# A change to a kernel

A Trainium2 kernel in raw Bass. Each change is traced through the code before it is run; then its result is given, and at the end why.

## The inputs

From the reference program:

~~~python
kernel_name = 'mk_xattn_ffn_d1_seqx_r8_71bc03'
~~~

The reference program's inputs, by name, type and shape:

~~~text
x: float32 [16, 128, 128]
ctx_1024: float32 [16, 128, 128]
L0_xattn_Wq: float32 [8, 64]
L0_xattn_bq: float32 [64]
L0_xattn_Wk: float32 [8, 64]
L0_xattn_bk: float32 [64]
L0_xattn_Wv: float32 [8, 64]
L0_xattn_bv: float32 [64]
L0_xattn_Wo: float32 [1024, 128]
L0_xattn_bo: float32 [128]
L0_ffn_router_w: float32 [128, 8]
L0_ffn_wv: float32 [8, 128, 512]
L0_ffn_sv: float32 [8, 1, 512]
L0_ffn_w: float32 [8, 128, 512]
L0_ffn_s: float32 [8, 1, 512]
L0_ffn_w1: float32 [8, 512, 128]
L0_ffn_s1: float32 [8, 1, 128]
~~~

## The kernel

This version passes the check below. Parts that the changes do not touch are left out, as marked.

~~~python
import math
from contextlib import ExitStack
import concourse.bass as bass
from concourse import mybir
ALU = mybir.AluOpType
ACT = mybir.ActivationFunctionType
AX_X = mybir.AxisListType.X
F32 = mybir.dt.float32
I32 = mybir.dt.int32
U32 = mybir.dt.uint32
P = 128
NT = 16
G = 4
NG = NT // G
H = 16
HD = 8
# ... lines 17 to 29 left out
MID_G = NG - 1
MID = -(-(TOP * TOKENS * MID_G // NG - E * (P - 1)) // P)
# ... lines 32 to 47 left out
def xattn_moe_kernel(nc, x, ctx, Wq, bq, Wk, bk, Wv, bv, Wo, bo, router_w, wv, sv, w, s, w1, s1, out):
    stack = ExitStack()
    with stack:
        def sb(name, shape, dt=F32):
            return stack.enter_context(nc.sbuf_tensor(name, shape, dt))
        def sem(name):
            return stack.enter_context(nc.semaphore(name))
        bank = [stack.enter_context(nc.psum_tensor(f"bank{i}", [P, 512], F32)) for i in range(8)]
# ... lines 56 to 70 left out
        ident = sb("ident", [P, P])
        ones = sb("ones", [P, P])
        before = sb("before", [P, P])
        head_mask = sb("head_mask", [P, H])
# ... lines 75 to 88 left out
        qT_rep = sb("qT_rep", [DK, H, HD])
# ... lines 90 to 96 left out
        q_proj = sb("q_proj", [P, HD + 1, H])
# ... lines 98 to 102 left out
        ctx_ig = sb("ctx_ig", [P, NT, HD, H])
# ... lines 104 to 109 left out
        xnT = sb("xnT", [P, G, P])
        qk = sb("qk", [P, 2, HD, H * H])
        neg_max = sb("neg_max", [P, 2, H])
        scoresT = sb("scoresT", [P, 2, P])
# ... lines 114 to 120 stand in the diff
        mv2 = sb("mv2", [P, NT, 2])
        vtmp2 = sb("vtmp2", [P, G])
        centre2 = sb("centre2", [P, G])
        root_p = sb("root_p", [P, G])
# ... lines 125 to 197 left out
        ld_small, ld_wo, ld_bo, ld_router, ld_sv = (sem(n) for n in (
            "ld_small", "ld_wo", "ld_bo", "ld_router", "ld_sv"))
        ld_x = [sem(f"ld_x{g}") for g in range(NG)]
        ld_ctx = [sem(f"ld_ctx{g}") for g in range(NG)]
        ld_wv, ld_wg, ld_gs, ld_w1, ld_s1 = (sem(n) for n in ("ld_wv", "ld_wg", "ld_gs", "ld_w1", "ld_s1"))
        pool_set = sem("pool_set")
        setup_pe, setup_dve, setup_step = sem("setup_pe"), sem("setup_dve"), sem("setup_step")
        ln1_mv, ln1_rstd, ln1_shift = sem("ln1_mv"), sem("ln1_rstd"), sem("ln1_shift")
        ln1_eps, ln1_centre = sem("ln1_eps"), sem("ln1_centre")
        ln1_stats = sem("ln1_stats")
        ctx_turned = sem("ctx_turned")
        xn_ready, xnT_psum, xnT_ready = sem("xn_ready"), sem("xnT_psum"), sem("xnT_ready")
        q_psum, qk_ready = sem("q_psum"), sem("qk_ready")
        sT_psum, sT_ready = sem("sT_psum"), sem("sT_ready")
        s_psum, max_ready, s_shifted = sem("s_psum"), sem("max_ready"), sem("s_shifted")
        p_ready, sum_ready, inv_ready = (sem(n) for n in ("p_ready", "sum_ready", "inv_ready"))
# ... lines 214 to 220 stand in the diff
            sem(n) for n in ("mv2_ready", "eps2_ready", "rstd2_ready", "centre2_ready", "shift2_ready"))
        xn2_ready, carry_ready, meta_ready = sem("xn2_ready"), sem("carry_ready"), sem("meta_ready")
        rows_ready, xn2T_psum, xn2T_ready, logits_psum = (
            sem(n) for n in ("rows_ready", "xn2T_psum", "xn2T_ready", "logits_psum"))
        logits_shifted, logits_exp, picked_ready, gates_ready, rank_psum, pos_ready = (
            sem(n) for n in ("logits_shifted", "logits_exp", "picked_ready", "gates_ready", "rank_psum", "pos_ready"))
        route_step = sem("route_step")
        scattered = [[sem(f"scattered{g}_{b}") for b in range(2)] for g in range(NG)]
        counts_psum, counts_read, table_step, early_ready, mid_ready, table_ready, spared = (
            sem(n) for n in ("counts_psum", "counts_read", "table_step", "early_ready", "mid_ready", "table_ready", "spared"))
        pool_table, left_ready = sem("pool_table"), sem("left_ready")
        prefilled = [sem(f"prefilled{g}") for g in range(NG)]
        xs_loaded = [sem(f"xs_loaded{b}") for b in range(XB)]
        y_sent = [sem(f"y_sent{b}") for b in range(XB)]
        xsT_psum, xsT_ready, gate_psum, val_psum = (
            sem(n) for n in ("xsT_psum", "xsT_ready", "gate_psum", "val_psum"))
        g_tile_ready, v_tile_ready = sem("g_tile_ready"), sem("v_tile_ready")
        act_ready, hid_ready, y_psum, yo_ready = (sem(n) for n in ("act_ready", "hid_ready", "y_psum", "yo_ready"))
# ... lines 239 to 241 left out
        got_rows = [sem(f"got_rows{n}") for n in range(len(CHUNKS))]
        pair_sum, fin_ready, stored = sem("pair_sum"), sem("fin_ready"), sem("stored")
        cleared, tokens_set, token_step, whose_ready, kept_psum = (
            sem(n) for n in ("cleared", "tokens_set", "token_step", "whose_ready", "kept_psum"))
        POOL_SET, EPS_SET = 17, 8
        SHARES = {3: 4, 4: 4, 6: 6, 7: 4, 8: 4, 10: 6, 11: 4}
        assert sum(SHARES.values()) == E * FC
        AHEAD = 2
        POOL_KEYS = 11
        NORM, LOGITS, PLACES = 6, 7, 8
# ... lines 252 to 258 stand in the diff
            t = g * G + (AHEAD + j - lag)
            if isinstance(t, int) and not 0 <= t < NT:
                return None
            return t, (AHEAD + j - lag) % 2
        def quarter_of(j, lag):
            return (AHEAD + j - lag) % G
        def q_bank(b):
            return bank[1 + 4 * b]
        def group_at(g, j, lag):
            if (AHEAD + j - lag) % G:
                return None
            n = g + (AHEAD + j - lag) // G
            return None if isinstance(n, int) and not 0 <= n < NG else (n,)
# ... lines 272 to 277 left out
        def second_on(t):
            return not isinstance(t, int) or t >= 2
        def first_on(t):
            return not isinstance(t, int) or t >= 1
# ... lines 282 to 284 left out
        def values(eng, t, b, g0, g1):
            many = g1 - g0
            keys = ctx_sb[:, t, :].rearrange("p (g i) -> p g i", g=H)
            return eng.tensor_tensor(pv[:, b, g0:g1, :, :],
                                     probs[:, b, :, g0:g1].rearrange("p h g -> p g h").unsqueeze(3).to_broadcast([P, many, H, HD]),
                                     keys[:, g0:g1, :].unsqueeze(2).to_broadcast([P, many, H, HD]), ALU.mult)
# ... lines 291 to 319 left out
        def experts_of(eng, table, at, many):
            table(eng.tensor_tensor_scan(tile_end[:, :], ones[:, 0:E], n_tiles[:, :], 0.0, ALU.mult, ALU.add))
            table(eng.tensor_tensor(passed[:, 0:many, :], tile_no[:, 0:many, :],
                                    tile_end[:, :].unsqueeze(1).to_broadcast([P, many, E]), ALU.is_ge))
# ... lines 324 to 326 left out
        def jumps_of(eng, table, at, many):
            table(eng.tensor_tensor(jumps[:, 0:many, :], passed[:, 0:many, :],
                                    jump[:, :].unsqueeze(1).to_broadcast([P, many, E]), ALU.mult))
# ... lines 330 to 335 left out
        twice = lambda w: w.unsqueeze(1).to_broadcast([w.shape[0], 2, DK])
        SMALL = ((q9[0:HD, :], Wq), (k9[0:HD, :], Wk), (q9[HD:HD + 1, :], bq.unsqueeze(0)),
                 (v9[0:HD, :].rearrange("p (a v) -> p a v", a=2), twice(Wv)), (k9[HD:HD + 1, :], bk.unsqueeze(0)),
                 (v9[HD:HD + 1, :].rearrange("p (a v) -> p a v", a=2), twice(bv.unsqueeze(0))))
        out_rows = out.rearrange("t p d -> p t d")
        with nc.Block() as block:
            @block.sync
            def _(sp):
# ... lines 344 to 368 left out
                for n in range(NG):
                    rows = blocks[:, n * G * P:(n + 1) * G * P, :].rearrange("e (p r) w -> p e (r w)", p=P)
                    sp.dma_start(rows, pad_rows[:, :, :].rearrange("p r w -> p (r w)").unsqueeze(1).to_broadcast([P, E, G * ROWW])).then_inc(
# ... lines 372 to 380 left out
                for g in range(EARLY_G, MID_G):
# ... lines 382 to 388 left out
                for g in range(MID_G, NG):
# ... lines 390 to 411 left out
            def _(pool):
# ... lines 413 to 418 left out
                built(pool.memset(ident[:, :], 0.0))
                built(pool.affine_select(out=ident[:, :], in_=ident[:, :], compare_op=ALU.not_equal, fill=1.0,
                                         base=0, pattern=[[-1, P]], channel_multiplier=1))
                built(pool.memset(head_mask[:, :], SCALE))
                built(pool.affine_select(out=head_mask[:, :], in_=head_mask[:, :], compare_op=ALU.is_ge, fill=0.0,
                                         base=0, pattern=[[-HD, H]], channel_multiplier=1))
                built(pool.affine_select(out=head_mask[:, :], in_=head_mask[:, :], compare_op=ALU.is_ge, fill=0.0,
                                         base=HD - 1, pattern=[[HD, H]], channel_multiplier=-1))
# ... lines 427 to 463 left out
                def second_rstd(n, first=0, end=G, done=None):
                    done = n + 1 if done is None else done
                    at, of = slice(n * G + first, n * G + end), slice(first, end)
                    pool.wait_ge(mean2_ready, n * G + end)
                    pool.tensor_tensor(centre2[:, of], mv2[:, at, 0], root_p[:, of], ALU.mult).then_inc(centre2_ready, 1)
                    pool.wait_ge(mv2_ready, n * G + end)
                    pool.tensor_tensor(vtmp2[:, of], mv2[:, at, 1], eps[:, of], ALU.add).then_inc(eps2_ready, 1)
                    pool.wait_ge(eps2_ready, done)
                    pool.tensor_tensor(rstd2[:, of], vtmp2[:, of], minus_half[:, of], ALU.pow).then_inc(rstd2_ready, 1)
                    pool.wait_ge(rstd2_ready, done)
                    pool.wait_ge(centre2_ready, done)
                    pool.tensor_tensor(shift2[:, of], centre2[:, of], rstd2[:, of], ALU.mult).then_inc(shift2_ready, 1)
                def step(g, j):
                    a = tile_at(g, j, 1)
                    if a and a[0] < POOL_TILES:
                        t, b = a
                        if t % G == 0:
                            pool.wait_ge(ld_ctx[t // G], 16)
                        pool.wait_ge(p_ready, t + 1)
# ... lines 483 to 489 stand in the diff
                        if a := group_at(g, j, lag):
                            to_send = sends(a[0])
                            if lag in to_send:
                                scatters(a[0], max([0] + [to_send[m] for m in to_send if m < lag]), to_send[lag])
                def scatters(n, first, end):
                    if first == 0:
                        pool.wait_ge(prefilled[n], 16)
                        pool.wait_ge(rows_ready, (n + 2) * TOP)
                        pool.wait_ge(meta_ready, (n + 1) * 2)
                        pool.wait_ge(pos_ready, n + 2)
                    rows, pos = rows_of[set_of(n)], pos_of[set_of(n)]
                    for m in range(first, end):
                        if n == EARLY_G and m and m % 2 == 0:
                            for half in scattered[n]:
                                pool.wait_ge(half, 16 * (m // 2))
                        if n >= MID_G and m >= 2:
                            pool.wait_ge(scattered[n][m % 2], 16 * (m // 2))
                        pool.indirect_dma_start(
                            out=routed[:, :],
                            out_offset=bass.IndirectOffsetOnAxis(ap=pos[:, m % TOP, m // TOP:m // TOP + 1], axis=0),
                            in_=rows[:, m // TOP, m % TOP, :], in_offset=None,
                            bounds_check=last_row).then_inc(scattered[n][m % 2], 16)
# ... lines 512 to 523 left out
                    else:
                        table(pool.tensor_tensor(early[:, 0:E], early_end[:, 1:], early_end[:, 0:E], ALU.subtract))
                        table(pool.tensor_scalar(jump_left[:, :], early[:, 1:E + 1], float(P), float(REGION), ALU.mult, ALU.add))
                    pool.tensor_scalar(left_no[:, :], tile_no[:, 0:LEFT, 0], early[:, 0:1], None,
                                       ALU.add).then_inc(left_ready, 1)
# ... lines 529 to 539 stand in the diff
                def owners(n):
                    c = (SENT + n) % XB
                    pool.wait_ge(xs_loaded[c], 16 * ((SENT + n) // XB + 1))
                    pool.tensor_copy(kept_dest[:, n:n + 1], xs_i[:, c, P:P + 1]).then_inc(token_step, 1)
                    pool.wait_ge(token_step, 2 * n + 1)
# ... lines 545 to 565 left out
            def _(act):
# ... lines 567 to 573 left out
                act.dma_start(out_bias[HD:HD + 1, :], bo.unsqueeze(0)).then_inc(ld_bo, 16)
                act.dma_start(sv_rows[:, :], sv.rearrange("e a (c p) -> (e a c) p", p=P)).then_inc(ld_sv, 16)
                act.dma_start(router[:, :], router_w).then_inc(ld_router, 16)
                def turn(g):
                    at = slice(g * G, g * G + G)
                    act.wait_ge(ld_ctx[g], 16)
                    nc.scalar.copy(ctx_ig[:, at, :, :],
                                   ctx_sb[:, at, :].rearrange("p t (h i) -> p t i h", h=H)).then_inc(ctx_turned, 1)
# ... lines 582 to 589 stand in the diff
                        t, b = a
                        act.wait_ge(sT_psum, t + 1)
                        if first_on(t):
                            act.wait_ge(s_psum, t)
                        nc.scalar.copy(scoresT[:, :, :].rearrange("p c t -> p (c t)"),
                                       bank[2][:, 0:2 * P]).then_inc(sT_ready, 1)
# ... lines 596 to 624 stand in the diff
                    if now == min(SHARES):
                        act.wait_ge(ld_w1, 16)
                        act.wait_ge(sv_ready, 1)
                    first = sum(SHARES[n] for n in SHARES if n < now)
# ... lines 629 to 631 left out
                def first_normed(t):
                    if t % G == 0:
                        act.wait_ge(ln1_shift, t // G + 1)
                    if second_on(t):
# ... lines 636 to 641 stand in the diff
                        act.wait_ge(zT_ready, t - 1)
                    nc.scalar.copy(invT[:, t % 2, :], bank[0][:, P:2 * P]).then_inc(invT_ready, 1)
                def residual(t):
                    act.wait_ge(o_psum, t + 1)
                    nc.scalar.activation(x_sb[:, t, :], bank[4][:, P:2 * P], ACT.Copy,
                                         accum_out=sum2[:, t:t + 1]).then_inc(x2_ready, 1)
# ... lines 648 to 655 left out
                def gates_in(n):
                    rows, gates = rows_of[set_of(n)], gates_of[set_of(n)]
                    act.wait_ge(gates_ready, n + 1)
                    nc.scalar.copy(rows[:, :, :, P + 1], gates[:, :, :]).then_inc(meta_ready, 1)
                def exponentials(t):
                    act.wait_ge(s_shifted, t + 1)
                    if second_on(t):
                        act.wait_ge(pv_pool, t - 1)
# ... lines 664 to 673 left out
                def turned(n):
                    act.wait_ge(xn2T_psum, n + 2)
                    act.wait_ge(logits_psum, n + 1)
                    nc.scalar.copy(xn2T[:, :, :].rearrange("p t n -> p (t n)"), bank[6][:, :]).then_inc(xn2T_ready, 1)
                def rows_but_gates(n):
# ... lines 679 to 683 left out
                    for k in range(TOP):
                        nc.scalar.copy(rows[:, :, k, 0:P], xn2[:, :, :]).then_inc(rows_ready, 1)
                    nc.scalar.copy(rows_i[:, :, :, P], dest[:, bass.ds(n * G, G), :]).then_inc(meta_ready, 1)
                def logits_exponentials(n):
                    act.wait_ge(logits_shifted, n + 1)
                    nc.scalar.activation(r3[:, :, :], r2[:, :, :], ACT.Exp).then_inc(logits_exp, 1)
                def value_weights(t, c):
# ... lines 691 to 698 left out
                    if second_on(t):
                        act.wait_ge(val_psum, t - 1)
                    nc.scalar.copy(v_tile[:, c % 2, :], v_sb[:, bass.ds(at, F)]).then_inc(v_tile_ready, 1)
                def rows_turned(t, c):
                    act.wait_ge(xsT_psum, t + 1)
                    nc.scalar.copy(xsT[:, c % 2, :], bank[0][:, 0:P]).then_inc(xsT_ready, 1)
                def gelu(t, c):
                    act.wait_ge(gate_psum, t + 1)
                    if second_on(t):
# ... lines 708 to 712 left out
                        value_weights(*a[:2])
                        rows_turned(*a[:2])
                    if a := ffn_tile(i, k, 1, (1,)):
                        gelu(*a[:2])
# ... lines 717 to 744 stand in the diff
                normed(NG - 1, 0, G - 1, NG)
                rows_turned(3, 3)
                value_weights(3, 3)
                gelu(2, 2)
# ... lines 749 to 753 left out
                logits_exponentials(NG - 1)
                load_gelu()
# ... lines 756 to 762 left out
                gates_in(NG - 1)
# ... lines 764 to 768 left out
            def _(pe):
                pe.sem_inc(logits_psum, 1)
                pe.sem_inc(xn2T_psum, 1)
                def keep_warm(many, at=bank[7]):
                    for _ in range(many):
                        nc.tensor.matmul(at[:, 0:P], ident[:, :], ident[:, :], start=True, stop=True)
                pe.wait_ge(pool_set, 2)
                keep_warm(9)
                pe.wait_ge(ld_small, 16 * len(SMALL))
                nc.tensor.transpose(bank[0][0:DK, 0:HD + 1], q9[:, :], ident[0:HD + 1, 0:HD + 1])
                nc.tensor.transpose(bank[0][0:DK, 16:17 + HD], k9[:, :], ident[0:HD + 1, 0:HD + 1])
                nc.tensor.transpose(bank[0][:, 32:33 + HD], v9[:, :], ident[0:HD + 1, 0:HD + 1]).then_inc(setup_pe, 1)
                keep_warm(6)
# ... lines 782 to 785 left out
                keep_warm(4)
                pe.wait_ge(setup_dve, 2)
                def value_product():
                    pe.wait_ge(ld_sv, 16)
                    nc.tensor.transpose(bank[6][:, 0:E * FC], sv_rows[:, :], ident[0:E * FC, 0:E * FC])
# ... lines 791 to 796 left out
                def value_turned():
                    pe.wait_ge(setup_dve, 4)
                    nc.tensor.transpose(bank[7][:, 0:P], o_projT[:, :], ident[:, :])
                    nc.tensor.transpose(bank[7][0:HD, P:2 * P], out_biasT[:, :], ident[:, :]).then_inc(setup_pe, 1)
                def step(g, j):
                    t_now = g * G + j
                    if a := tile_at(g, j, -1):
                        t, b = a
                        pe.wait_ge(xnT_ready, t + 1)
                        if second_on(t):
                            pe.wait_ge(qk_ready, t - 1)
                        elif t == 0:
                            pe.wait_ge(setup_dve, 3)
                        nc.tensor.matmul(q_bank(b)[:, 0:P], xnT[:, quarter_of(j, -1), :],
                                         q_proj[:, 0:HD, :].rearrange("p i h -> p (i h)"),
# ... lines 812 to 825 stand in the diff
                            pe.wait_ge(sT_ready, t)
                        pe.wait_ge(qk_ready, t + 1)
                        for c in range(2):
                            part = bank[2][:, c * P:(c + 1) * P]
                            for i in range(HD):
# ... lines 831 to 842 stand in the diff
                            pe.wait_ge(s_shifted, t)
                        nc.tensor.matmul(bank[3][:, 0:H * H], xnT[:, quarter_of(j, 0), :],
                                         q_proj[:, HD, :].unsqueeze(2).to_broadcast([P, H, H]), start=True, stop=False)
                    if a := tile_at(g, j, 0):
                        t, b = a
                        pe.wait_ge(sT_ready, t + 1)
                        for c in range(2):
                            mm = nc.tensor.matmul(bank[3][:, c * P:(c + 1) * P], scoresT[:, c, :], ident[:, :],
                                                  start=False, stop=(c == 1), is_transpose=True)
                        mm.then_inc(s_psum, 1)
                    if a := tile_at(g, j, 2):
                        value_sum(a[0])
                    if a := group_at(g, j, LOGITS):
                        second_turn(a[0])
                    if t_now == EARLY_TABLE:
                        counts(EARLY_G)
                    if isinstance(g, int) and (g, j) == (-1, 3):
# ... lines 860 to 876 stand in the diff
                    if first_on(t):
                        pe.wait_ge(x2_ready, t)
                    for key in range(H):
                        if t == NT - 1 and key == H // 2:
                            pe.wait_ge(pv_dve, NT + 1)
                        mm = nc.tensor.matmul(bank[4][:, 0:P], pv[:, t % 2, key, :, :].rearrange("p h i -> p (h i)"), ident[:, :],
                                              start=(key == 0), stop=(key == H - 1), is_transpose=True)
                    mm.then_inc(zT_psum, 1)
                def output_sum(t):
                    pe.wait_ge(zT_ready, t + 1)
                    o = bank[4][:, P:2 * P]
                    nc.tensor.matmul(o, zT[:, t % 2, :], o_proj[:, :], start=True, stop=False)
                    nc.tensor.matmul(o, bias_col[:, :].to_broadcast([P, P]), ident[:, :], start=False, stop=False,
                                     is_transpose=True)
                    nc.tensor.matmul(o, ident[:, :], x_sb[:, t, :], start=False, stop=True).then_inc(o_psum, 1)
                def second_turn(n):
                    pe.wait_ge(xn2T_ready, n + 1)
                    for m in range(G):
                        pe.wait_ge(xn2_ready, n * G + (m + 1))
                        mm = nc.tensor.transpose(bank[6][:, m * P:m * P + P], xn2[:, m, :], ident[:, :])
                    mm.then_inc(xn2T_psum, 1)
                def router_product(n):
                    pe.wait_ge(xn2T_ready, n + 2)
                    pe.wait_ge(pos_ready, n + 1)
                    if n >= EARLY_G:
                        pe.wait_ge(counts_read, n - EARLY_G + 1)
                    for m in range(G):
                        mm = nc.tensor.matmul(bank[7][:, m * E:m * E + E], xn2T[:, m, :], router[:, :],
                                              start=True, stop=True)
                    mm.then_inc(logits_psum, 1)
                def places(n):
                    pe.wait_ge(picked_ready, n + 1)
                    rank = bank[7][:, 64:64 + G * E]
                    nc.tensor.matmul(rank, before[:, :], picked_at(n), start=True, stop=False)
                    nc.tensor.matmul(rank, ones[:, :], runs[:, :, 0:G].rearrange("p e t -> p t e"),
                                     start=False, stop=True).then_inc(rank_psum, 1)
                def counts(groups):
                    pe.wait_ge(carry_ready, groups)
                    pe.wait_ge(pos_ready, groups + 1)
                    if groups == NG:
                        nc.tensor.matmul(bank[7][:, 128:128 + LEVELS * E], ones[:, :],
                                         runs[:, :, 0:G + 1:G // (LEVELS - 1)].rearrange("p e t -> p t e"),
                                         start=True, stop=True).then_inc(counts_psum, 1)
                    else:
                        nc.tensor.matmul(bank[7][:, 128:128 + E], ones[:, :], carry_at(groups), start=True, stop=True).then_inc(counts_psum, 1)
# ... lines 922 to 926 left out
                def turn_rows(t, c, r):
                    pe.wait_ge(xs_loaded[c % XB], uses(r, c) * 16)
                    if first_on(t):
                        pe.wait_ge(xsT_ready, t)
                    else:
                        pe.wait_ge(invT_ready, NT)
                    nc.tensor.transpose(bank[0][:, 0:P], xs[:, c % XB, 0:P], ident[:, :]).then_inc(xsT_psum, 1)
                def products(t, c, ahead=True, halves=(0, 1)):
# ... lines 935 to 937 left out
                    if second_on(t):
# ... lines 939 to 951 left out
                def down(t, c):
# ... lines 953 to 958 left out
                    elif second_on(t):
# ... lines 960 to 966 left out
                def ffn(i, k):
                    if a := ffn_tile(i, k, 2, (2,)):
                        turn_rows(*a)
                    if a := ffn_tile(i, k, 1, (1,)):
                        products(*a[:2], ahead=k + 1 < XB)
                    if a := ffn_tile(i, k, 0, (0,)):
# ... lines 973 to 992 stand in the diff
                down(1, 1)
                turn_rows(4, 4, 0)
                second_turn(NG - 1)
                products(3, 3)
                router_product(NG - 1)
                down(2, 2)
                turn_rows(5, 5, 0)
                products(4, 4)
                down(3, 3)
                turn_rows(6, 6, 0)
                products(5, 5)
                places(NG - 1)
                down(4, 4)
                ffn_steps(pe, ffn, 4, {5: lambda: counts(NG)})
                nc.tensor.matmul(bank[7][:, 0:LAST * P], ident[:, :], x_sb[:, DONE[-2]:, :].rearrange("p t d -> p (t d)"),
# ... lines 1008 to 1016 left out
            def _(dve):
# ... lines 1018 to 1040 left out
                small(v.tensor_copy(qT_rep[:, :, :], bank[0][0:DK, 0:HD].unsqueeze(1).to_broadcast([DK, H, HD])))
                small(v.tensor_reduce(wq_sum[:, :], bank[0][0:DK, 0:HD], AX_X, ALU.add))
                small(v.tensor_scalar(bq_rep[:, :], bank[0][0:DK, HD:HD + 1].to_broadcast([DK, P]), wq_sum[:, 0:1], None,
# ... lines 1044 to 1054 left out
                small(v.tensor_tensor(q_proj[:, :, :], bank[1][:, 0:HD + 1].unsqueeze(2).to_broadcast([P, HD + 1, H]),
                                      head_mask[:, :].unsqueeze(1).to_broadcast([P, HD + 1, H]), ALU.mult))
                v.scalar_tensor_tensor(q_proj[:, :, :], bank[1][:, 16:17 + HD].unsqueeze(2).to_broadcast([P, HD + 1, H]),
# ... lines 1058 to 1072 left out
                def step(g, j):
                    if a := tile_at(g, j, 0):
                        t, b = a
                        if isinstance(t, int) and t in (0, G):
                            dve.wait_ge(ctx_turned, 1 if t == 0 else NG)
                        dve.wait_ge(q_psum, t + 1)
                        if second_on(t):
                            dve.wait_ge(sT_psum, t - 1)
                        v.tensor_tensor(qk[:, b, :, :].rearrange("p i (h g) -> p i h g", h=H),
# ... lines 1082 to 1089 stand in the diff
                            for n in range(2, NG):
                                statistics(n)
# ... lines 1092 to 1097 stand in the diff
                        sums(a[0])
                    if a := tile_at(g, j, 1):
                        value_share(a[0], first_key(a[0]))
                    if a := group_at(g, j, PLACES):
                        choices(a[0])
                    if g * G + j == EARLY_TABLE + 1:
                        early_counts()
                def maximum(t):
                    b = t % 2
                    dve.wait_ge(s_psum, t + 1)
                    scores = bank[3][:, 0:H * H].rearrange("p (h g) -> p h g", h=H)
                    v.tensor_reduce(neg_max[:, b, :], scores, AX_X, ALU.max, negate=True).then_inc(max_ready, 1)
                    dve.wait_ge(max_ready, t + 1)
                    if second_on(t):
                        dve.wait_ge(p_ready, t - 1)
                    v.tensor_tensor(shifted[:, b, :, :], scores,
                                    neg_max[:, b, :].unsqueeze(2).to_broadcast([P, H, H]), ALU.add).then_inc(s_shifted, 1)
                def value_share(t, first, end=H):
                    dve.wait_ge(p_ready, t + 1)
                    if second_on(t):
                        dve.wait_ge(zT_psum, t - 1)
                    values(v, t, t % 2, first, end).then_inc(pv_dve, 1)
                def sums(t):
                    b = t % 2
                    dve.wait_ge(p_ready, t + 1)
# ... lines 1123 to 1130 stand in the diff
                        v.tensor_copy(bias_col[:, :], bank[6][:, 64:65])
                    dve.wait_ge(zT_psum, t + 1)
                    dve.wait_ge(invT_ready, t + 1)
                    if second_on(t):
                        dve.wait_ge(o_psum, t - 1)
                    v.tensor_tensor(zT[:, t % 2, :], bank[4][:, 0:P], invT[:, t % 2, :], ALU.mult).then_inc(zT_ready, 1)
                def wide(x):
                    return x.unsqueeze(2).to_broadcast
                def choices(n):
                    maxima(n)
                    ranked(n)
                def maxima(n):
                    logits = bank[7][:, 0:G * E].rearrange("p (t e) -> p t e", t=G)
                    dve.wait_ge(logits_psum, n + 2)
                    v.memset(pause_dve[:, 1:2], 0.0)
                    for m in range(G):
                        v.max(top8[:, m, :], logits[:, m, :]).then_inc(route_step, 1)
                    dve.wait_ge(route_step, n * CHAIN + 4)
                    v.tensor_copy(best, top8[:, :, 0]).then_inc(route_step, 1)
                    v.tensor_tensor(r2[:, :, 0:E], logits, wide(top8[:, :, 0])([P, G, E]), ALU.subtract)
                    dve.wait_ge(route_step, n * CHAIN + 5)
                    v.tensor_tensor(r2[:, :, E:], top8[:, :, 0:TOP], wide(best)([P, G, TOP]),
                                    ALU.subtract).then_inc(logits_shifted, 1)
                def ranked(n):
                    logits = bank[7][:, 0:G * E].rearrange("p (t e) -> p t e", t=G)
                    for m in range(G):
                        v.max_index(order[:, m, :], top8[:, m, :], logits[:, m, :]).then_inc(route_step, 1)
                    dve.wait_ge(route_step, n * CHAIN + 9)
                    v.tensor_tensor(pick[:, :, :, :], expert_col.unsqueeze(1).to_broadcast([P, TOP, G, E]),
                                    order[:, :, 0:TOP].rearrange("p t k -> p k t").unsqueeze(3).to_broadcast([P, TOP, G, E]),
                                    ALU.is_equal).then_inc(route_step, 1)
                    dve.wait_ge(route_step, n * CHAIN + 10)
                    v.tensor_reduce(picked_at(n), pick[:, :, :, :].rearrange("p k t e -> p t e k"),
                                    AX_X, ALU.add).then_inc(route_step, 1)
                    dve.wait_ge(route_step, n * CHAIN + 11)
                    v.tensor_tensor_scan(runs[:, :, :].rearrange("p e t -> p (e t)"),
                                         keep[:, :, :].rearrange("p e t -> p (e t)"),
                                         picked_of[n % 2][:, :, :].rearrange("p e t -> p (e t)"),
                                         0.0, ALU.mult, ALU.add).then_inc(picked_ready, 1)
                    v.tensor_reduce(carry_at(n + 1), picked_of[n % 2][:, :, :], AX_X, ALU.add).then_inc(carry_ready, 1)
                def positions(n):
# ... lines 1172 to 1178 left out
                    v.tensor_tensor(slot_of[:, :, :, :], pick[:, :, :, :],
                                    rank.unsqueeze(1).to_broadcast([P, TOP, G, E]), ALU.mult).then_inc(route_step, 1)
                    dve.wait_ge(route_step, n * CHAIN + 12)
                    v.reciprocal(r_inv, r_sum).then_inc(route_step, 1)
# ... lines 1183 to 1195 left out
                def early_counts():
                    dve.wait_ge(counts_psum, 1)
                    v.tensor_tensor(over[:, :, 0:most], in_bank.unsqueeze(2).to_broadcast([P, E, most]),
# ... lines 1199 to 1209 left out
                def mid_table():
                    dve.wait_ge(counts_psum, 2)
                    dve.wait_ge(left_ready, 1)
                    v.tensor_tensor(over[:, :, 0:MID_G * G], in_bank.unsqueeze(2).to_broadcast([P, E, MID_G * G]),
                                    tile_edges[:, :, 1:MID_G * G + 1], ALU.is_ge).then_inc(counts_read, 1)
                    dve.wait_ge(counts_read, 2)
                    table(v.tensor_reduce(n_tiles[:, :], over[:, :, 0:MID_G * G], AX_X, ALU.add))
# ... lines 1217 to 1225 left out
                def late_ends():
                    dve.wait_ge(counts_psum, 3)
                    dve.wait_ge(left_ready, 2)
                    table(v.tensor_tensor(over2[:, :, :, :].rearrange("p a e t -> p (a e) t"),
                                          bank[7][:, 128:128 + LEVELS * E].unsqueeze(2).to_broadcast([P, LEVELS * E, NT]),
                                          tile_edges[:, :, :].unsqueeze(1).to_broadcast([P, LEVELS, E, NT]), ALU.is_gt))
# ... lines 1232 to 1238 left out
                def late_passed():
                    table(v.tensor_tensor(passed2[:, :, :], tile_no[:, 0:LEFT, 0].unsqueeze(2).to_broadcast([P, LEFT, LEVELS * E]),
                                          tile_end2[:, :].unsqueeze(1).to_broadcast([P, LEFT, LEVELS * E]), ALU.is_ge))
# ... lines 1242 to 1246 left out
                def late_offsets():
                    table(v.tensor_tensor(jumps2[:, :, :], passed2[:, :, :],
                                          flat(jump2[:, :, :]).unsqueeze(1).to_broadcast([P, LEFT, LEVELS * E]), ALU.mult))
# ... lines 1250 to 1255 left out
                def gate_weights(t, c):
# ... lines 1257 to 1261 left out
                    if second_on(t):
# ... lines 1263 to 1265 left out
                def hidden(t, c):
                    dve.wait_ge(val_psum, t + 1)
                    dve.wait_ge(act_ready, t + 1)
                    if second_on(t):
                        dve.wait_ge(y_psum, t - 1)
                    v.tensor_tensor(hid[:, c % 2, :], bank[3 + c % 2][:, :], act_sb[:, c % 2, :],
                                    ALU.mult).then_inc(hid_ready, 1)
# ... lines 1273 to 1279 left out
                def ffn(i, k):
                    if a := ffn_tile(i, k, 2, (2,)):
                        gate_weights(*a[:2])
                    if a := ffn_tile(i, k, 1, (1,)):
                        hidden(*a[:2])
                    if a := ffn_tile(i, k, 0, (0,)):
                        gated(*a[:2])
                for t in STEADY:
                    step(t // G, t % G)
# ... lines 1289 to 1306 stand in the diff
                gate_weights(3, 3)
                hidden(2, 2)
                gated(1, 1)
                gate_weights(4, 4)
                hidden(3, 3)
                maxima(NG - 1)
                gated(2, 2)
                gate_weights(5, 5)
                ranked(NG - 1)
                gate_weights(6, 6)
                hidden(4, 4)
                gated(3, 3)
                positions(NG - 1)
                hidden(5, 5)
# ... lines 1321 to 1361 left out
~~~

## The check

Each version is built for the chip and then run in the instruction-level simulator with its race detector on. The run must end, and the outputs must be finite and agree with the reference within bounds. A version can fail by a data race, a semaphore race, a deadlock, NaN or inf, wrong values, a read of memory that it has not written, or a refusal by the build. The simulator fills memory that was never written with NaN and refuses most reads of bytes that still belong to an earlier tile.

## Change 1, to the kernel above

~~~diff
--- before.py
+++ after.py
@@ -114,7 +114,8 @@
         shifted = sb("shifted", [P, 2, H, H])
         probs = sb("probs", [P, 2, H, H])
         rowsum = sb("rowsum", [P, 2, H])
-        rowinv = sb("rowinv", [P, 2, H, HD])
+        rowinv = sb("rowinv", [P, 2, H])
+        inv_wide = sb("inv_wide", [P, 2, P])
         pv = sb("pv", [P, 2, H, H, HD])
         zT = sb("zT", [P, 2, P])
         invT = sb("invT", [P, 2, P])
@@ -214,7 +215,7 @@
         pv_pool, pv_dve = sem("pv_pool"), sem("pv_dve")
         zT_psum, zT_ready, o_psum, x2_ready = (sem(n) for n in ("zT_psum", "zT_ready", "o_psum", "x2_ready"))
         sv_ready, bias_psum = sem("sv_ready"), sem("bias_psum")
-        inv_psum, invT_ready = sem("inv_psum"), sem("invT_ready")
+        wide_ready, inv_psum, invT_ready = sem("wide_ready"), sem("inv_psum"), sem("invT_ready")
         w1_scaled = sem("w1_scaled")
         mean2_ready = sem("mean2_ready")
         mv2_ready, eps2_ready, rstd2_ready, centre2_ready, shift2_ready = (
@@ -252,7 +253,9 @@
         EARLY_TABLE = EARLY_G * G + 3
         POOL_TILES = NT - 1
         def first_key(t):
-            return POOL_KEYS if t < POOL_TILES else 0
+            if t >= POOL_TILES:
+                return 0
+            return POOL_KEYS if t < PLACES - 1 else POOL_KEYS - 2
         def sends(n):
             return {9: 2, 10: 3, 11: 5, 12: G * TOP} if n < EARLY_G - 1 else {9: 2, 11: G * TOP}
         def tile_at(g, j, lag):
@@ -483,7 +486,7 @@
                         pool.wait_ge(pv_dve, t + 1)
                         if second_on(t):
                             pool.wait_ge(zT_psum, t - 1)
-                        values(pool, t, b, 0, POOL_KEYS).then_inc(pv_pool, 1)
+                        values(pool, t, b, 0, first_key(t)).then_inc(pv_pool, 1)
                     if a := group_at(g, j, NORM):
                         second_rstd(a[0])
                     for lag in range(PLACES + 1, PLACES + 1 + G):
@@ -529,11 +532,10 @@
                 for t in STEADY:
                     step(t // G, t % G)
                 left_table(False)
+                second_rstd(NG - 1, 0, G - 1, NG)
                 scatters(NG - 2, 0, 2)
-                second_rstd(NG - 1, 0, G - 1, NG)
-                scatters(NG - 2, 2, 4)
                 second_rstd(NG - 1, G - 1, G, NG + 1)
-                scatters(NG - 2, 4, 6)
+                scatters(NG - 2, 2, 6)
                 left_table(True)
                 scatters(NG - 2, 6, G * TOP)
                 scatters(NG - 1, 0, G * TOP)
@@ -582,8 +584,20 @@
                 def load_gelu():
                     nc.scalar.activation(pause_act[:, :], eps[:, 0:1], ACT.Gelu_apprx_tanh)
                 def step(g, j):
+                    if a := tile_at(g, j, -2):
+                        t, b = a
+                        act.wait_ge(xnT_psum, t + 1)
+                        if t >= G + 1:
+                            act.wait_ge(inv_psum, t - G)
+                        if t >= G:
+                            act.wait_ge(s_psum, t - (G - 1))
+                        nc.scalar.copy(xnT[:, quarter_of(j, -2), :], bank[0][:, 0:P]).then_inc(xnT_ready, 1)
+                    if a := tile_at(g, j, 3):
+                        inverse_turned(a[0])
                     if a := tile_at(g, j, 1):
                         exponentials(a[0])
+                    if a := tile_at(g, j, 2):
+                        inverse_wide(a[0])
                     if a := group_at(g, j, PLACES):
                         turned(a[0])
                     if a := tile_at(g, j, 0):
@@ -596,29 +610,22 @@
                     for n, turns in enumerate(((-1, 0), (-1, 3), (0, 0), (0, 1))):
                         if (g, j) == turns:
                             turn(n)
+                    if a := tile_at(g, j, 3):
+                        residual(a[0])
                     if a := group_at(g, j, LOGITS):
                         normed(a[0], 0, G // 2)
                     if a := tile_at(g, j, 3):
-                        residual(a[0])
                         second_mean(a[0])
                         second_squares(a[0])
                     if a := group_at(g, j, LOGITS):
                         normed(a[0], G // 2)
-                    if a := tile_at(g, j, 2):
-                        inverse_turned(a[0])
+                    if a := tile_at(g, j, -3):
+                        first_normed(a[0])
                     if a := group_at(g, j, PLACES):
                         logits_exponentials(a[0])
                         rows_but_gates(a[0])
-                    if a := tile_at(g, j, -2):
-                        t, b = a
-                        act.wait_ge(xnT_psum, t + 1)
-                        if t >= G:
-                            act.wait_ge(s_psum, t - (G - 1))
-                        nc.scalar.copy(xnT[:, quarter_of(j, -2), :], bank[0][:, 0:P]).then_inc(xnT_ready, 1)
                     if g * G + j in SHARES:
                         value_scales(g * G + j)
-                    if a := tile_at(g, j, -3):
-                        first_normed(a[0])
                     if a := group_at(g, j, PLACES + 1):
                         gates_in(a[0])
                 def value_scales(now):
@@ -636,6 +643,12 @@
                         act.wait_ge(xnT_psum, t - 1)
                     nc.scalar.activation(xn[:, t % 2, :], x_sb[:, t, :], ACT.Identity, scale=rstd[:, t:t + 1],
                                          bias=shift[:, t:t + 1]).then_inc(xn_ready, 1)
+                def inverse_wide(t):
+                    act.wait_ge(inv_ready, t + 1)
+                    if second_on(t):
+                        act.wait_ge(inv_psum, t - 1)
+                    nc.scalar.copy(inv_wide[:, t % 2, :].rearrange("p (h i) -> p h i", h=H),
+                                   rowinv[:, t % 2, :].unsqueeze(2).to_broadcast([P, H, HD])).then_inc(wide_ready, 1)
                 def inverse_turned(t):
                     act.wait_ge(inv_psum, t + 1)
                     if second_on(t):
@@ -717,28 +730,31 @@
                 first_normed(0)
                 for t in STEADY:
                     step(t // G, t % G)
+                inverse_turned(NT - 3)
                 exponentials(NT - 1)
+                inverse_wide(NT - 2)
                 turned(NG - 2)
                 residual(NT - 3)
+                inverse_wide(NT - 1)
+                inverse_turned(NT - 2)
                 second_mean(NT - 3)
                 second_squares(NT - 3)
-                inverse_turned(NT - 2)
+                logits_exponentials(NG - 2)
+                inverse_turned(NT - 1)
                 rows_but_gates(NG - 2)
-                logits_exponentials(NG - 2)
                 residual(NT - 2)
                 second_mean(NT - 2)
                 second_squares(NT - 2)
-                inverse_turned(NT - 1)
+                load_gelu()
                 value_weights(0, 0)
-                load_gelu()
-                gates_in(NG - 2)
                 rows_turned(0, 0)
-                residual(NT - 1)
                 rows_turned(1, 1)
                 value_weights(1, 1)
+                residual(NT - 1)
                 gelu(0, 0)
                 second_mean(NT - 1)
                 second_squares(NT - 1)
+                gates_in(NG - 2)
                 rows_turned(2, 2)
                 value_weights(2, 2)
                 gelu(1, 1)
@@ -812,14 +828,20 @@
                                          start=True, stop=True).then_inc(q_psum, 1)
                     if isinstance(g, int) and (g, j) == (-1, AHEAD):
                         value_product()
+                    if a := group_at(g, j, PLACES + 1):
+                        places(a[0])
                     if a := tile_at(g, j, -2):
                         t, b = a
+                        if t >= 6:
+                            pe.wait_ge(invT_ready, t - 5)
                         pe.wait_ge(xn_ready, t + 1)
                         if first_on(t):
                             pe.wait_ge(xnT_ready, t)
                         nc.tensor.transpose(bank[0][:, 0:P], xn[:, b, :], ident[:, :]).then_inc(xnT_psum, 1)
                         if isinstance(t, int) and t < 2:
                             keep_warm(2)
+                    if a := tile_at(g, j, 3):
+                        turn_inverse(a[0])
                     if a := tile_at(g, j, 0):
                         t, b = a
                         if first_on(t):
@@ -831,12 +853,10 @@
                                 mm = nc.tensor.matmul(part, qk[:, b, i, c * P:(c + 1) * P], ident[:, :],
                                                       start=(i == 0), stop=(i == HD - 1), is_transpose=True)
                         mm.then_inc(sT_psum, 1)
-                    if a := group_at(g, j, PLACES + 1):
-                        places(a[0])
+                    if a := group_at(g, j, PLACES):
+                        router_product(a[0])
                     if a := tile_at(g, j, 3):
                         output_sum(a[0])
-                    if a := group_at(g, j, PLACES):
-                        router_product(a[0])
                     if a := tile_at(g, j, 0):
                         t, b = a
                         if first_on(t):
@@ -860,17 +880,17 @@
                         value_turned()
                     if isinstance(g, int) and (g, j) == (0, G - 1):
                         pe.wait_ge(ld_router, 16)
+                def turn_inverse(t):
+                    pe.wait_ge(wide_ready, t + 1)
+                    if first_on(t):
+                        pe.wait_ge(invT_ready, t)
+                    nc.tensor.transpose(bank[0][:, P:2 * P], inv_wide[:, t % 2, :], ident[:, :]).then_inc(inv_psum, 1)
                 def value_sum(t):
                     if not first_on(t):
                         pe.wait_ge(sv_ready, 1)
                         pe.wait_ge(ld_bo, 16)
                         nc.tensor.matmul(bank[6][:, 64:65], out_bias[:, :], ones[0:HD + 1, 0:1],
                                          start=True, stop=True).then_inc(bias_psum, 1)
-                    pe.wait_ge(inv_ready, t + 1)
-                    if first_on(t):
-                        pe.wait_ge(invT_ready, t)
-                    nc.tensor.transpose(bank[0][:, P:2 * P], rowinv[:, t % 2, :, :].rearrange("p h i -> p (h i)"),
-                                        ident[:, :]).then_inc(inv_psum, 1)
                     pe.wait_ge(pv_dve, t + 1)
                     if t < POOL_TILES:
                         pe.wait_ge(pv_pool, t + 1)
@@ -973,20 +993,23 @@
                         down(*a[:2])
                 for t in STEADY:
                     step(t // G, t % G)
+                turn_inverse(NT - 3)
                 output_sum(NT - 3)
                 router_product(NG - 2)
+                turn_inverse(NT - 2)
                 value_sum(NT - 2)
-                places(NG - 2)
+                turn_inverse(NT - 1)
                 output_sum(NT - 2)
-                keep_warm(9, bank[5])
+                keep_warm(12, bank[5])
+                turn_rows(0, 0, 0)
                 value_sum(NT - 1)
-                counts(MID_G)
-                turn_rows(0, 0, 0)
-                output_sum(NT - 1)
                 turn_rows(1, 1, 0)
                 products(0, 0)
+                output_sum(NT - 1)
+                places(NG - 2)
                 turn_rows(2, 2, 0)
                 products(1, 1)
+                counts(MID_G)
                 down(0, 0)
                 turn_rows(3, 3, 0)
                 products(2, 2)
@@ -1082,8 +1105,6 @@
                                         q_bank(b)[:, 0:P].rearrange("p (i h) -> p i h", i=HD).unsqueeze(3).to_broadcast([P, HD, H, H]),
                                         ctx_ig[:, t, :, :].unsqueeze(2).to_broadcast([P, HD, H, H]),
                                         ALU.mult).then_inc(qk_ready, 1)
-                    if a := tile_at(g, j, 3):
-                        z_scaled(a[0])
                     if a := tile_at(g, j, 1):
                         if a[0] == 0:
                             projection_parts()
@@ -1092,6 +1113,8 @@
                         maximum(a[0])
                         if a[0] == 1:
                             output_projection()
+                    if a := tile_at(g, j, 3):
+                        z_scaled(a[0])
                     if a := group_at(g, j, PLACES + 1):
                         positions(a[0])
                     if a := tile_at(g, j, 2):
@@ -1123,8 +1146,8 @@
                     v.tensor_reduce(rowsum[:, b, :], probs[:, b, :, :], AX_X, ALU.add).then_inc(sum_ready, 1)
                     dve.wait_ge(sum_ready, t + 1)
                     if second_on(t):
-                        dve.wait_ge(zT_psum, t - 1)
-                    v.reciprocal(rowinv[:, b, :, :], rowsum[:, b, :].unsqueeze(2).to_broadcast([P, H, HD])).then_inc(inv_ready, 1)
+                        dve.wait_ge(wide_ready, t - 1)
+                    v.reciprocal(rowinv[:, b, :], rowsum[:, b, :]).then_inc(inv_ready, 1)
                 def z_scaled(t):
                     if t == 0:
                         dve.wait_ge(bias_psum, 1)
@@ -1289,18 +1312,19 @@
                 maximum(NT - 1)
                 z_scaled(NT - 3)
                 sums(NT - 2)
+                sums(NT - 1)
+                maxima(NG - 2)
                 early_table()
-                choices(NG - 2)
-                sums(NT - 1)
                 z_scaled(NT - 2)
                 value_share(NT - 1, 0, H // 2)
                 value_share(NT - 1, H // 2)
-                positions(NG - 2)
                 gate_weights(0, 0)
+                ranked(NG - 2)
                 z_scaled(NT - 1)
                 gate_weights(1, 1)
+                positions(NG - 2)
+                hidden(0, 0)
                 mid_table()
-                hidden(0, 0)
                 gate_weights(2, 2)
                 hidden(1, 1)
                 gated(0, 0)
~~~

### Trace

1. The hunks in order.
 - `rowinv` shrinks from [P, 2, H, HD] to [P, 2, H]; `inv_wide` [P, 2, P] and semaphore `wide_ready` are new.
 - `first_key` gives 11 keys below t=7, 9 for t=7..14, 0 for t=15; Pool uses it as its end.
 - The Pool tail moves `second_rstd(NG - 1, 0, G - 1, NG)` ahead of the group 2 scatters.
 - ACT's step is reordered: xnT copy, `inverse_turned` (lag 3, was 2), `exponentials`, new `inverse_wide` (lag 2). The ACT tail is reordered too.
 - PE gets `turn_inverse` at lag 3, split out of `value_sum`. `places` and `router_product` move earlier. There is a new `invT_ready` wait in the bank[0] transpose. The PE tail is reordered.
 - On DVE, `z_scaled` follows `maximum`, the reciprocal becomes [P, H], and the tail splits `choices(2)`.

2. Step numbers. With s = g*G+j and AHEAD=2, the tile at a lag is s+2-lag. Lag -3 is s+5, lag -2 is s+4, lag 0 is s+2, lag 1 is s+1, lag 2 is s, lag 3 is s-1. The tail starts at `turn_inverse(13)`, so the last steady step is s=13.

3. Does every byte of the new path exist before it is read? `sums(t)` writes `rowinv[:, b, :]` and raises `inv_ready` to t+1. `inverse_wide(t)` waits for t+1 and writes all 16x8 elements of its slot. `turn_inverse(t)` waits `wide_ready, t + 1`. The (h i) layout matches the old row. The operands are a ScalarE copy SBUF to SBUF and a PE transpose into PSUM, both legal.

4. Are slots reused safely? `inverse_wide(t)` waits `inv_psum, t - 1`, so the transpose of t-2 has finished. `sums(t)` waits `wide_ready, t - 1`, so the copy of `rowinv` slot t-2 has finished. `inverse_turned(t)` keeps its `zT_ready, t - 1`. For t=15 these are 14 and 14, both reached.

5. Bank[0] is shared by columns 0:P and P:2P, and the Trainium skill's PSUM page makes PE writing one part while ScalarE reads another a collision.
 - At s=1, PE transposes tile 5, then `turn_inverse(0)` raises `inv_psum` to 1. ACT's copy of tile 5 has t >= G+1 and waits `inv_psum, 1`, so it starts after both writes.
 - At s=2, tile 6 waits `invT_ready, 1` and `xnT_ready, 6`, so both reads are over.
 - At s=8, tile 12 waits `invT_ready, 7` and `xnT_ready, 12`; its copy waits `inv_psum, 8`.
 - The last is tile 15 at s=11: `invT_ready, 10`, copy `inv_psum, 11`.
 - Later `turn_inverse(t)` waits `invT_ready, t`, and `turn_rows(0)` waits `invT_ready, NT`. The bank is ordered throughout.

6. Does the steady step deadlock? At s=8, PE's `turn_inverse(7)` needs `wide_ready` 8, raised by ACT at s=7. ACT's `inverse_wide(8)` needs `inv_ready` 9 from DVE `sums(8)`, which needs `p_ready` 9 (ACT s=7) and, ahead of it on DVE, `z_scaled(7)`: `zT_psum` 8 (PE s=7) and `invT_ready` 8 (earlier in ACT's step). `exponentials(9)` needs `maximum(9)`, fed by `s_psum` 10 from PE s=7. No edge points back.

7. Routing order. `places(1)` at s=11 waits `picked_ready, 2`, made by DVE at s=10. `router_product(n)` waits `xn2T_ready`, which follows `inverse_wide` and needs nothing later on PE. `places` writes bank[7] only after `max_index` has finished, through the `route_step` waits ahead of the scan.

8. Keys. Pool writes 0 to `first_key(t)` and DVE writes from `first_key(t)` to H: 11+5, then 9+7, then 0+16 in two halves. `value_sum` waits for both semaphores. The division is complete.

9. Bank[4]. `output_sum(t)` follows `zT_ready, t + 1`, so DVE's read is over; `value_sum(t)` follows `x2_ready, t`, so ACT's residual read of t-1 is over. The tail keeps this: `value_sum(14)` waits 14, `value_sum(15)` waits 15.

10. Tail liveness. ACT's `inverse_turned(13)` frees `z_scaled(13)`, then `output_sum(13)`. `inverse_wide(14)` needs `sums(14)`. `turned(2)` frees `router_product(2)` and `maxima(2)`. `inverse_wide(15)` needs `sums(15)`, whose `p_ready` 16 comes from `exponentials(15)` earlier on ACT. `inverse_turned(15)` needs `zT_ready` 14, so `turn_rows(0)` can run before `value_sum(15)`. `positions(2)` waits on `places(2)`, behind `output_sum(15)`; that needs `z_scaled(15)`, ahead of `positions(2)` on DVE. `hidden(0, 0)` stands before `mid_table`, whose counts follow `products(1, 1)`. No cycle is printed.

11. Pool tail. `second_rstd(3, 0, 3)` waits `mean2_ready, 15`, from `second_mean(14)`, which needs no scatter of group 2. `shift2` was last read by `normed(2)` at s=13, ahead of `second_mean(14)` on ACT. `scatters(2, 0, 2)` waits `meta_ready, 6`, `pos_ready, 4` and `rows_ready`, all still produced.

12. Does the feed-forward enter bank[4] too early? `hidden` reads `bank[3 + c % 2]`, so `products(1, 1)` writes bank[4]. ACT's `residual(15)` reads bank[4] and now follows `rows_turned(1)` and `value_weights(1, 1)`; earlier it preceded them, so a wait for `xsT_ready` 2 or `v_tile_ready` 2 used to cover it. Now only an explicit wait such as one on `x2_ready` would. The waits of `products` for t=1 are left out. Had such a wait also applied to t=0, `products(0, 0)` ahead of `output_sum(15)` would hang. The point stays open.

13. Split `choices(2)`. `maxima(2)` gives `route_step` its five increments, and `ranked(2)` continues the same chain with only `early_table`, `z_scaled`, `value_share` and `gate_weights` between; their printed semaphores are others. `keep_warm(12, bank[5])` comes after the last `qk` read, which PE has waited for.

14. Weighing. The riskiest new printed access is the pair in bank[0], closed by `pe.wait_ge(invT_ready, t - 5)` and `act.wait_ge(inv_psum, t - G)`. The remaining doubt is bank[4] between `products(1, 1)` and `residual(15)`, a possible race that depends on left-out lines. The printed lines establish no fault, so a pass is forecast, with a data race as the main alternative.

Verdict before the run: it passes the check (chance of passing: 62 in 100).

### Result

The version passed the check. It also gave the right result on a Trainium2 chip.

## Why change 1 passed

A near version failed with a data race:

~~~text
PsumBankConflict: PSUM bank conflict (core 0): Activation READ(bank0) and the earlier PE WRITE(bank0) both use PSUM bank 0, partitions 0-31, and nothing orders them: the earlier instruction is PE instruction #125 and engine Activation is only synchronized with PE instructions through #124.
Prior Instruction I-2596 :  PE Matmult wait:S[wide_ready]>=1 out=[dt.float32@bank0_set+128:[[512, 128], [1, 128]]] in=[dt.float32@ident_set:[[128, 128], [1, 128]], dt.float32@inv_wide_set:[[256, 128], [1, 128]]] start_tensor_calc=True stop_tensor_calc=True is_transpose=True tile_size=(128, 128) tile_position=(0, 0)  update:S[inv_psum]++1
[cut]
~~~

From that version to this one:

~~~diff
--- before.py
+++ after.py
@@ -588,4 +588,6 @@
                         t, b = a
                         act.wait_ge(xnT_psum, t + 1)
+                        if t >= G + 1:
+                            act.wait_ge(inv_psum, t - G)
                         if t >= G:
                             act.wait_ge(s_psum, t - (G - 1))
~~~

`bank[0]` takes two PE writes in one step. The transpose of tile t goes to columns 0 to 127, then `turn_inverse(t - 5)` goes to columns 128 to 255. ACT's xnT copy reads the first part and now stands ahead of `inverse_turned`. Its `act.wait_ge(xnT_psum, t + 1)` covers only the first write. The rule comes from the message and the Trainium skill's PSUM page: engines may not touch one bank in the same partitions at once, even in disjoint columns.

The line that holds is `act.wait_ge(inv_psum, t - G)` under `t >= G + 1`. For tile 5 it asks for 1, which `turn_inverse(0)` raises. The near version lacks exactly this. Its message names a PE write at `bank0_set+128` from `inv_wide`, with `wide_ready` >= 1 and `inv_psum` raised: `turn_inverse(0)`. It is PE #125, and ACT is ordered only through #124, likely tile 5's transpose. The ACT read is likely tile 5's copy, since the message gives no id for it. The remaining `s_psum` wait asks for 2, already met by tile 1, so it does not cover #125.

In the other direction, `pe.wait_ge(invT_ready, t - 5)` keeps tile t's transpose behind ACT's read of inverse t - 6. The new wait closes no cycle: `turn_inverse(0)` needs `wide_ready` 1, which ACT raised one step earlier.

The trace in hindsight. Step 5 decided it: it ran the pair at s=1, found `inv_psum` 1 for tile 5, and named both waits that order `bank[0]`. The near version's message confirms that the ACT-side wait is needed. 

Step 12 left `bank[4]` open between `products(1, 1)` and `residual(15)`, because the waits of `products` are left out. The race detector reported nothing there, so that doubt is settled for the checker; which line orders the pair is not printed. The simulator's pass does not settle the hazard on the chip, where one right result is reported. Step 13 leaned in part on `early_table`, and step 10 on feed-forward waits, that are left out.

To carry over. When a reorder puts a second PE write to a PSUM bank right behind the write that another engine waits for, check that this engine's read also waits for the second write, or that the second write waits for this read, even when the columns are disjoint, and that this wait closes no cycle.
